# Choice gathers: two completion semaphores per ring slot, and a rolling window of two indirect DMAs in flight

A Trainium2 kernel in raw Bass, reviewed for correctness before it was run.

## The reference

~~~python
import numpy as np
import jax
import jax.numpy as jnp
def _softmax(x, axis=-1):
    return jax.nn.softmax(x, axis=axis)
def _gelu(x):
    return jax.nn.gelu(x, approximate=True)
def _silu(x):
    return jax.nn.silu(x)
def _sigmoid(x):
    return jax.nn.sigmoid(x)
def _layernorm(x, axis=-1, eps=1e-05):
    m = jnp.mean(x, axis=axis, keepdims=True)
    v = jnp.var(x, axis=axis, keepdims=True)
    return (x - m) / jnp.sqrt(v + eps)
def _scatter_add(tgt, idx, src, axis=0):
    return tgt.at[idx].add(src)
def _segment_sum(src, seg, n):
    return jax.ops.segment_sum(src, seg, n)
kernel_name = 'mk_hybrid_d1_jaxref_r8_6d8276'
def setup_inputs(seed: int=0):
    np.random.seed(seed)
    _w = jnp.asarray
    def _L0_attn_a_setup():
        import jax, jax.numpy as jnp
        import numpy as np
        B, T, C = (8, 128, 256)
        def wkv(time_decay, time_first, k, v):
            w = -jnp.exp(time_decay)
            u = time_first
            b, t, c = k.shape
            k_t = jnp.transpose(k, (1, 0, 2))
            v_t = jnp.transpose(v, (1, 0, 2))
            def step(carry, kv):
                p, q, o = carry
                kt, vt = kv
                no = jnp.maximum(o, u + kt)
                A = jnp.exp(o - no)
                Bc = jnp.exp(u + kt - no)
                y = (A * p + Bc * vt) / (A * q + Bc)
                no2 = jnp.maximum(w + o, kt)
                A2 = jnp.exp(w + o - no2)
                B2 = jnp.exp(kt - no2)
                return ((A2 * p + B2 * vt, A2 * q + B2, no2), y)
            init = (jnp.zeros((b, c), k.dtype), jnp.zeros((b, c), k.dtype), jnp.full((b, c), -1e+38, k.dtype))
            _, y = jax.lax.scan(step, init, (k_t, v_t))
            return jnp.transpose(y, (1, 0, 2))
        key = jax.random.key(seed)
        k1, k2, k3, k4, k5 = jax.random.split(key, 5)
        x = jax.random.normal(k1, (B, T, C), dtype=jnp.float32)
        W_rvk = jax.random.normal(k2, (3 * C, C), dtype=jnp.float32) / np.sqrt(C).astype(np.float32)
        W_out = jax.random.normal(k3, (C, C), dtype=jnp.float32) / np.sqrt(C).astype(np.float32)
        time_decay = jax.random.normal(k4, (C,), dtype=jnp.float32) * 0.1
        time_first = jax.random.normal(k5, (C,), dtype=jnp.float32) * 0.1
        return {'x': x, 'W_rvk': W_rvk, 'W_out': W_out, 'time_decay': time_decay, 'time_first': time_first}
    _L0_attn_a_in = _L0_attn_a_setup()
    def _L0_attn_b_setup():
        import jax, jax.numpy as jnp
        import numpy as np
        B, S, HID, QK, H = (2, 256, 256, 256, 16)
        DK, DV = (QK // H, HID // H)
        EPS = 1e-05
        key = jax.random.key(seed)
        ks = jax.random.split(key, 8)
        sd = 1.0 / np.sqrt(HID)
        inp = {'x': jax.random.normal(ks[0], (B, S, HID), jnp.float32), 'wq': jax.random.normal(ks[1], (HID, QK), jnp.float32) * sd, 'bq': jnp.zeros((QK,), jnp.float32), 'wk': jax.random.normal(ks[2], (HID, QK), jnp.float32) * sd, 'bk': jnp.zeros((QK,), jnp.float32), 'wv': jax.random.normal(ks[3], (HID, HID), jnp.float32) * sd, 'bv': jnp.zeros((HID,), jnp.float32), 'wg': jax.random.normal(ks[4], (HID, HID), jnp.float32) * sd, 'bg': jnp.zeros((HID,), jnp.float32), 'wo': jax.random.normal(ks[5], (HID, HID), jnp.float32) * sd, 'bo': jnp.zeros((HID,), jnp.float32), 'gn_w': jnp.ones((HID,), jnp.float32), 'gn_b': jnp.zeros((HID,), jnp.float32), 'gamma': 1.0 - jnp.exp(jnp.linspace(-np.log(32.0), -np.log(512.0), H)).astype(jnp.float32)}
        return inp
    _L0_attn_b_in = _L0_attn_b_setup()
    def _L0_ffn_setup():
        import jax, jax.numpy as jnp
        import numpy as np
        B, T, D = (2, 128, 256)
        E, F, K = (64, 64, 4)
        S, HS = (2, 64 * 4)
        key = jax.random.key(seed)
        ks = jax.random.split(key, 9)
        s = 0.02
        f32 = jnp.float32
        return {'x': jax.random.normal(ks[0], (B, T, D), f32), 'router_w': jax.random.normal(ks[1], (D, E), f32) * s, 'router_bias': jnp.zeros((E,), f32), 'wg': jax.random.normal(ks[2], (E, D, F), f32) * s, 'wu': jax.random.normal(ks[3], (E, D, F), f32) * s, 'wd': jax.random.normal(ks[4], (E, F, D), f32) * s, 'swg': jax.random.normal(ks[5], (S, D, HS), f32) * s, 'swu': jax.random.normal(ks[6], (S, D, HS), f32) * s, 'swd': jax.random.normal(ks[7], (S, HS, D), f32) * s}
    _L0_ffn_in = _L0_ffn_setup()
    _d = {'L0_attn_a_x': _L0_attn_a_in['x'], 'L0_attn_a_W_rvk': _L0_attn_a_in['W_rvk'], 'L0_attn_a_W_out': _L0_attn_a_in['W_out'], 'L0_attn_a_time_decay': _L0_attn_a_in['time_decay'], 'L0_attn_a_time_first': _L0_attn_a_in['time_first'], 'L0_attn_b_wq': _L0_attn_b_in['wq'], 'L0_attn_b_bq': _L0_attn_b_in['bq'], 'L0_attn_b_wk': _L0_attn_b_in['wk'], 'L0_attn_b_bk': _L0_attn_b_in['bk'], 'L0_attn_b_wv': _L0_attn_b_in['wv'], 'L0_attn_b_bv': _L0_attn_b_in['bv'], 'L0_attn_b_wg': _L0_attn_b_in['wg'], 'L0_attn_b_bg': _L0_attn_b_in['bg'], 'L0_attn_b_wo': _L0_attn_b_in['wo'], 'L0_attn_b_bo': _L0_attn_b_in['bo'], 'L0_attn_b_gn_w': _L0_attn_b_in['gn_w'], 'L0_attn_b_gn_b': _L0_attn_b_in['gn_b'], 'L0_attn_b_gamma': _L0_attn_b_in['gamma'], 'L0_ffn_router_w': _L0_ffn_in['router_w'], 'L0_ffn_router_bias': _L0_ffn_in['router_bias'], 'L0_ffn_wg': _L0_ffn_in['wg'], 'L0_ffn_wu': _L0_ffn_in['wu'], 'L0_ffn_wd': _L0_ffn_in['wd'], 'L0_ffn_swg': _L0_ffn_in['swg'], 'L0_ffn_swu': _L0_ffn_in['swu'], 'L0_ffn_swd': _L0_ffn_in['swd']}
    _x0 = _d['L0_attn_a_x']
    _d['L0_attn_a_x'] = jax.random.normal(jax.random.fold_in(jax.random.key(seed), 1), (4, 1024, 256), dtype=_x0.dtype)
    del _x0
    return _d
def reference(L0_attn_a_x, L0_attn_a_W_rvk, L0_attn_a_W_out, L0_attn_a_time_decay, L0_attn_a_time_first, L0_attn_b_wq, L0_attn_b_bq, L0_attn_b_wk, L0_attn_b_bk, L0_attn_b_wv, L0_attn_b_bv, L0_attn_b_wg, L0_attn_b_bg, L0_attn_b_wo, L0_attn_b_bo, L0_attn_b_gn_w, L0_attn_b_gn_b, L0_attn_b_gamma, L0_ffn_router_w, L0_ffn_router_bias, L0_ffn_wg, L0_ffn_wu, L0_ffn_wd, L0_ffn_swg, L0_ffn_swu, L0_ffn_swd):
    def _L0_attn_a_ref(x, W_rvk, W_out, time_decay, time_first):
        import jax, jax.numpy as jnp
        import numpy as np
        B, T, C = (8, 128, 256)
        def wkv(time_decay, time_first, k, v):
            w = -jnp.exp(time_decay)
            u = time_first
            b, t, c = k.shape
            k_t = jnp.transpose(k, (1, 0, 2))
            v_t = jnp.transpose(v, (1, 0, 2))
            def step(carry, kv):
                p, q, o = carry
                kt, vt = kv
                no = jnp.maximum(o, u + kt)
                A = jnp.exp(o - no)
                Bc = jnp.exp(u + kt - no)
                y = (A * p + Bc * vt) / (A * q + Bc)
                no2 = jnp.maximum(w + o, kt)
                A2 = jnp.exp(w + o - no2)
                B2 = jnp.exp(kt - no2)
                return ((A2 * p + B2 * vt, A2 * q + B2, no2), y)
            init = (jnp.zeros((b, c), k.dtype), jnp.zeros((b, c), k.dtype), jnp.full((b, c), -1e+38, k.dtype))
            _, y = jax.lax.scan(step, init, (k_t, v_t))
            return jnp.transpose(y, (1, 0, 2))
        rvk = jnp.einsum('btc,dc->btd', x, W_rvk)
        r, v, k = jnp.split(rvk, 3, axis=-1)
        y = jax.nn.sigmoid(r) * wkv(time_decay, time_first, k, v)
        return jnp.einsum('btc,dc->btd', y, W_out)
    def _L0_attn_b_ref(x, wq, bq, wk, bk, wv, bv, wg, bg, wo, bo, gn_w, gn_b, gamma):
        import jax, jax.numpy as jnp
        import numpy as np
        B, S, HID, QK, H = (2, 256, 256, 256, 16)
        DK, DV = (QK // H, HID // H)
        EPS = 1e-05
        b, s, hid = x.shape
        h = gamma.shape[0]
        dk = wq.shape[1] // h
        dv = hid // h
        q = (x @ wq + bq).reshape(b, s, h, dk).transpose(0, 2, 1, 3)
        k = (x @ wk + bk).reshape(b, s, h, dk).transpose(0, 2, 1, 3)
        v = (x @ wv + bv).reshape(b, s, h, dv).transpose(0, 2, 1, 3)
        idx = jnp.arange(s)
        diff = idx[:, None] - idx[None, :]
        expn = jnp.maximum(diff, 0).astype(x.dtype)
        dmask = jnp.where(diff >= 0, gamma[:, None, None] ** expn, 0.0)
        scores = jnp.einsum('bhnd,bhmd->bhnm', q, k) * dmask
        ret = jnp.einsum('bhnm,bhmv->bhnv', scores, v)
        mean = ret.mean(axis=(2, 3), keepdims=True)
        var = ((ret - mean) ** 2).mean(axis=(2, 3), keepdims=True)
        norm = (ret - mean) * jax.lax.rsqrt(var + EPS)
        norm = norm * gn_w.reshape(h, dv)[None, :, None, :] + gn_b.reshape(h, dv)[None, :, None, :]
        ro = norm.transpose(0, 2, 1, 3).reshape(b, s, hid)
        gate = jax.nn.silu(x @ wg + bg)
        out = gate * ro @ wo + bo
        return out
    def _L0_ffn_ref(x, router_w, router_bias, wg, wu, wd, swg, swu, swd):
        import jax, jax.numpy as jnp
        import numpy as np
        B, T, D = (2, 128, 256)
        E, F, K = (64, 64, 4)
        S, HS = (2, 64 * 4)
        b, t, d = x.shape
        flat = x.reshape(b * t, d)
        n = flat.shape[0]
        logits = flat @ router_w
        scores = jax.nn.softmax(logits, axis=-1)
        _, topk_idx = jax.lax.top_k(logits + router_bias, K)
        topk_scores = jnp.take_along_axis(scores, topk_idx, axis=-1)
        topk_scores = topk_scores / topk_scores.sum(axis=-1, keepdims=True)
        comb = jnp.zeros((n, E), dtype=flat.dtype).at[jnp.arange(n)[:, None], topk_idx].set(topk_scores)
        g = jax.nn.silu(jnp.einsum('nd,edf->nef', flat, wg))
        u = jnp.einsum('nd,edf->nef', flat, wu)
        routed = jnp.einsum('ne,nef,efd->nd', comb, g * u, wd)
        sg = jax.nn.silu(jnp.einsum('nd,sdh->nsh', flat, swg))
        su = jnp.einsum('nd,sdh->nsh', flat, swu)
        shared = jnp.einsum('nsh,shd->nd', sg * su, swd)
        return (routed + shared).reshape(b, t, d)
    x = L0_attn_a_x
    x = x + _L0_attn_a_ref(_layernorm(x, axis=-1), L0_attn_a_W_rvk, L0_attn_a_W_out, L0_attn_a_time_decay, L0_attn_a_time_first)
    x = x + _L0_ffn_ref(_layernorm(x, axis=-1), L0_ffn_router_w, L0_ffn_router_bias, L0_ffn_wg, L0_ffn_wu, L0_ffn_wd, L0_ffn_swg, L0_ffn_swu, L0_ffn_swd)
    x = x + _L0_attn_b_ref(_layernorm(x, axis=-1), L0_attn_b_wq, L0_attn_b_bq, L0_attn_b_wk, L0_attn_b_bk, L0_attn_b_wv, L0_attn_b_bv, L0_attn_b_wg, L0_attn_b_bg, L0_attn_b_wo, L0_attn_b_bo, L0_attn_b_gn_w, L0_attn_b_gn_b, L0_attn_b_gamma)
    x = x + _L0_ffn_ref(_layernorm(x, axis=-1), L0_ffn_router_w, L0_ffn_router_bias, L0_ffn_wg, L0_ffn_wu, L0_ffn_wd, L0_ffn_swg, L0_ffn_swu, L0_ffn_swd)
    return x
_drawn_inputs = setup_inputs
def setup_inputs(seed=0):
    import zlib
    import numpy as np
    out = dict(_drawn_inputs(seed))
    spreads = {'L0_attn_b_bq': (0.0, 0.1),
     'L0_attn_b_bk': (0.0, 0.1),
     'L0_attn_b_bv': (0.0, 0.1),
     'L0_attn_b_bg': (0.0, 0.1),
     'L0_attn_b_bo': (0.0, 0.1),
     'L0_attn_b_gn_w': (1.0, 0.2),
     'L0_attn_b_gn_b': (0.0, 0.1),
     'L0_ffn_router_bias': (0.0, 0.8)}
    factors = {'L0_attn_a_time_decay': 2.845,
     'L0_attn_a_time_first': 3.613,
     'L0_ffn_router_w': 8.0,
     'L0_ffn_wg': 8.0,
     'L0_ffn_wu': 8.0,
     'L0_ffn_wd': 8.0}
    for name, (base, spread) in spreads.items():
        noise = np.random.default_rng([zlib.crc32(name.encode()), seed]).standard_normal(out[name].shape)
        drawn = base * np.exp(spread * noise) if base else spread * noise
        out[name] = jnp.asarray(drawn.astype(out[name].dtype))
    for name, factor in factors.items():
        out[name] = (out[name] * factor).astype(out[name].dtype)
    return out
~~~

## The kernel before

This version passed the check below.

Parts that the change does not touch are left out, as marked.

~~~python
from contextlib import ExitStack
import concourse.bass as bass
from concourse import mybir
P = 128
F32 = mybir.dt.float32
BF16 = mybir.dt.bfloat16
I32 = mybir.dt.int32
U32 = mybir.dt.uint32
ALU = mybir.AluOpType
ACT = mybir.ActivationFunctionType
AX_X = mybir.AxisListType.X
EPS = 1e-5
class Arena:
    def __init__(self, tensor, floats):
        self.tensor, self.floats, self.at = tensor, floats, 0
    def take(self, *shape, at=None):
        n = 1
        for s in shape:
            n *= s
        start = self.at if at is None else at
        assert start + n <= self.floats, (start, n, self.floats)
        if at is None:
# ... lines 23 to 31 left out
class Sems:
# ... lines 33 to 35 left out
    def __call__(self, name):
        if name not in self.known:
            self.known[name] = self.nc.alloc_semaphore(name=f"{self.phase}_{name}")
# ... lines 39 to 42 left out
class Chain:
    def __init__(self, engine, sem, per_turn=0, turn=0, before=0):
        self.engine, self.sem, self.n = engine, sem, 0
        self.base = per_turn * turn + before
    def step(self, instruction):
        self.n += 1
# ... lines 49 to 58 left out
def time_mix(nc, k, x, w_rvk, w_out, time_decay, time_first):
    B, T, C = x.shape
    TB = T // P
    CH = C // P
    N = 512
    BLK = N // P
    HALVES = B * T // N
    UNITS = HALVES * CH
    RING = 4
    R_MIN = 36.0
    assert T == 2 * N and CH == 2 and BLK == 4 and 2 * C == N
    arena = k.arena
    arena.at = 0
# ... lines 72 to 99 left out
    xv = x.rearrange("b (h t p) c -> (b h) p t c", p=P, t=BLK)
    def place(n):
        return n // (2 * CH), n // CH % 2, n % CH
    with ExitStack() as ctx:
        sem = Sems(nc, ctx, "mix")
        rkv = [[ctx.enter_context(nc.psum_tensor(f"mix_{g}{c}", [P, N], F32)) for g in "kvr"] for c in range(2)]
        banks = [ctx.enter_context(nc.psum_tensor(f"mix_{g}", [P, N], F32)) for g in ("tp", "op")]
        block = ctx.enter_context(nc.Block())
        def sums(engine, steps, n):
            b, h, c = place(n)
            i, before = n % RING, slice(h * N, (h + 1) * N)
            engine.wait_ge(sem("pq_ready"), n + 1)
            engine.wait_ge(sem("exp1"), n + 1)
            engine.tensor_tensor(num[:, i, :], wa[:, i, :], p[:, b % 2, c, before], ALU.mult)
            steps.step(engine.tensor_tensor(wa[:, i, :], wa[:, i, :], q[:, b % 2, c, before], ALU.mult))
            steps.step(engine.tensor_tensor(vs[:, i, :], wb[:, i, :], vs[:, i, :], ALU.mult))
            steps.settled()
# ... lines 117 to 129 left out
        def _(act):
# ... lines 131 to 142 left out
            def exps(n):
                c, i = place(n)[2], n % RING
                _, pv, pr = rkv[n % 2]
                act.wait_ge(sem("k_free"), n + 1)
# ... lines 147 to 164 left out
            def invert(n):
                i = n % RING
                if n < UNITS - 1:
                    act.wait_ge(sem("sums_ready"), n + 1)
                else:
                    act.wait_ge(sem("last_sums"), 1)
                steps.link(act.activation(wa[:, i, :], wa[:, i, :], ACT.Ln))
# ... lines 172 to 185 left out
            for n in range(UNITS + 2):
                if n >= 2:
                    invert(n - 2)
                if n % 2 == 0 and 2 <= n // 2 + 1 < HALVES:
                    copy_transposes(n // 2 + 1)
                if n + 1 < UNITS:
                    exps(n + 1)
                if n % 2 == 0 and n // 2 + 2 < HALVES:
                    normalise(n // 2 + 2)
        @block.tensor
        def _(pe):
# ... lines 197 to 220 left out
            def output(g):
                pe.wait_ge(sem("y_ready"), CH * (g + 1))
                for i, bank in enumerate(banks):
                    pe.wait_ge(sem("tp_read"), CH * min(g + 3, HALVES - 1) + i + 1)
                    if g:
                        pe.wait_ge(sem("op_read"), CH * (g - 1) + i + 1)
# ... lines 227 to 237 left out
            for n in range(UNITS + 3):
                if n + 2 < UNITS:
                    project(n + 2)
                if n % 2 == 1 and (n + 3) // 2 < HALVES:
                    transposes((n + 3) // 2)
                if n % 2 == 0 and n >= 4:
                    output((n - 4) // 2)
        @block.gpsimd
        def _(pool):
# ... lines 247 to 255 left out
            for n in range(UNITS):
                if n < UNITS - 1:
                    sums(pool, steps, n).then_inc(sem("sums_ready"), 1)
                if n % 2 == 0 and n // 2 + 3 < HALVES:
                    power(n // 2 + 3)
        @block.vector
        def _(dve):
            dve.memset(r_min, R_MIN).then_inc(sem("setup"), 1)
            for c in range(CH):
                dve.memset(o[:, c, 0:1], -1e38).then_inc(sem("setup"), 1)
                for turn in range(2):
                    dve.memset(p[:, turn, c, 0:1], 0.0).then_inc(sem("setup"), 1)
                    dve.memset(q[:, turn, c, 0:1], 0.0).then_inc(sem("setup"), 1)
            SETUP = 1 + 5 * CH
            steps = Chain(dve, sem("steps"))
# ... lines 271 to 282 left out
                steps.settled()
                for j in range(BLK):
                    steps.step(dve.bn_aggr(moments[:, g, j, :], stats[:, g, j, :]))
                steps.settled()
                steps.step(dve.tensor_scalar(rstd[:, g], moments[:, g, :, 1], EPS, None, ALU.add))
                steps.link(dve.tensor_scalar(offset[:, g], moments[:, g, :, 0], -1.0, None, ALU.mult))
                dve.sem_inc(sem("var_ready"), 1)
            def differences(n):
                _, h, c = place(n)
                before, after = slice(h * N, (h + 1) * N), slice(h * N + 1, (h + 1) * N + 1)
                pk = rkv[n % 2][0]
                dve.wait_ge(sem("k_ready"), n + 1)
                steps.link(dve.tensor_tensor_scan(o[:, c, after], fall[:, c:c + 1].to_broadcast([P, N]), pk[:, :],
                                                  o[:, c, h * N:h * N + 1], ALU.add, ALU.max))
                dve.scalar_tensor_tensor(delta[:, n % RING, :], pk[:, :], decay[:, c:c + 1], o[:, c, before],
                                         ALU.add, ALU.subtract).then_inc(sem("k_free"), 1)
            def states(n):
                b, h, c = place(n)
                i, after, start = n % RING, slice(h * N + 1, (h + 1) * N + 1), slice(h * N, h * N + 1)
                dve.wait_ge(sem("exp2"), n + 1)
                dve.wait_ge(sem("v_ready"), n + 1)
                steps.step(dve.tensor_tensor(bv2, b2[:, i, :], rkv[n % 2][1][:, :], ALU.mult))
                steps.step(dve.tensor_tensor_scan(q[:, b % 2, c, after], a2[:, i, :], b2[:, i, :], q[:, b % 2, c, start],
                                                  ALU.mult, ALU.add))
                dve.wait_ge(sem("steps"), steps.n - 1)
                dve.sem_inc(sem("v_free"), 1)
                steps.link(dve.tensor_tensor_scan(p[:, b % 2, c, after], a2[:, i, :], bv2, p[:, b % 2, c, start],
                                                  ALU.mult, ALU.add))
                dve.sem_inc(sem("pq_ready"), 1)
            def outputs(n):
                dve.wait_ge(sem("inverse"), n + 1)
                dve.tensor_tensor(yt[:, n // CH % 2, n % CH, :], num[:, n % RING, :], wa[:, n % RING, :], ALU.mult)\
                    .then_inc(sem("y_ready"), 1)
            def add_output(g):
                for j in range(2):
                    dve.wait_ge(sem("op_full"), 2 * g + j + 1)
                    tiles = k.res[:, BLK * g + 2 * j:BLK * g + 2 * j + 2, :]
                    dve.tensor_tensor(tiles, tiles, banks[j][:, :].rearrange("p (j c) -> p j c", c=C), ALU.add)\
                        .then_inc(sem("op_read"), 1)
            statistics(0)
            leads()
            statistics(1)
            statistics(2)
            differences(0)
            for n in range(UNITS + 4):
                if n + 1 < UNITS:
                    differences(n + 1)
                if n % 2 == 1 and (n + 5) // 2 < HALVES:
                    statistics((n + 5) // 2)
                if n < UNITS:
                    states(n)
                if n % 2 == 1 and n >= 5:
                    add_output((n - 5) // 2)
                if 2 <= n < UNITS + 2:
                    outputs(n - 2)
                if n == UNITS - 1:
                    sums(dve, steps, n).then_inc(sem("last_sums"), 1)
            dve.wait_ge(sem("op_read"), 2 * HALVES)
class Slots:
    TAIL = 8
    NOWHERE = 32768
    def __init__(self, nc, tokens, width, experts, choices):
        self.tiles = tokens * choices // P + experts
        self.pairs = tokens * choices
        assert self.pairs <= self.NOWHERE
        self.x = [nc.dram_tensor(f"slots_x{turn}", (self.tiles * P, width + tail), F32, kind="Internal").ap()
                  for turn, tail in ((1, 0), (2, self.TAIL))]
        self.y = nc.dram_tensor("slots_y", (self.tiles * P, width), F32, kind="Internal").ap()
        self.y_of = nc.dram_tensor("pairs_y", (self.pairs, width), F32, kind="Internal").ap()
        self.expert = nc.dram_tensor("slots_expert", (self.tiles,), I32, kind="Internal").ap()
class Choices:
    def __init__(self, k, sem, ring, transfers, first=0):
        self.k, self.sem, self.ring, self.transfers, self.first = k, sem, ring, transfers, first
        self.G, self.K = ring.shape[1], ring.shape[2]
    def free(self, engine, t):
        if t - self.first >= self.G:
            engine.wait_ge(self.sem("added"), 2 * self.K * ((t - self.first - self.G) // 2 + 1))
    def gather(self, pool, t, apart=False):
        self.free(pool, t)
        for i in range(self.K):
            pool.indirect_dma_start(out=self.ring[:, t % self.G, i, :], in_=self.k.slots.y, out_offset=None,
                                    in_offset=bass.IndirectOffsetOnAxis(ap=self.k.slot[:, t, i:i + 1], axis=0))\
                .then_inc(self.sem(f"in{t % self.G}"), 16)
            if apart and i % 2 == 1:
                pool.wait_ge(self.sem(f"in{t % self.G}"), 16 * (self.K * ((t - self.first) // self.G) + i + 1))
    def load(self, sp, t):
        self.free(sp, t)
        rows = self.k.slots.y_of.rearrange("(t p i) d -> t p i d", p=P, i=self.K)
        sp.dma_start(self.ring[:, t % self.G], rows[t]).then_inc(self.sem(f"in{t % self.G}"), 16)
    def add_pair(self, dve, pair, turn, place):
        for i in range(self.K):
            self.add_part(dve, pair, turn, place, i)
    def add_part(self, dve, pair, turn, place, i):
        k = self.k
        for j in range(2):
            if i == 0:
                dve.wait_ge(self.sem(f"in{place + j}"), 16 * self.transfers * turn + 16 * self.transfers)
            else:
                dve.wait_ge(self.sem("added"), 2 * self.K * (pair - self.first // 2) + 2 * i + j - 1)
            tile = one_tile(k.res, 2 * pair + j)
            weight = k.gate[:, bass.ds(2 * pair + j, 1), i:i + 1].rearrange("p o i -> p (o i)")
            dve.scalar_tensor_tensor(tile, self.ring[:, place + j, i, :], weight, tile, ALU.mult, ALU.add)\
                .then_inc(self.sem("added"), 1)
    def settled(self, dve, pairs):
        dve.wait_ge(self.sem("added"), 2 * self.K * (pairs - self.first // 2))
def experts(nc, k, phase, turn, scatters, early, sum_tiles, router_w, router_bias, w_gu, w_d, sw_gu, sw_d, out=None):
    NT, D = k.res.shape[1], k.res.shape[2]
    E = router_w.shape[1]
    F = w_d.shape[1]
    K = 4
    KH = D // P
    BLK = 4
    N = BLK * P
    NB = NT // BLK
    SH = sw_d.shape[0] // P
    NX = k.slots.tiles
    slots = k.slots
    x_slots = slots.x[scatters]
    FB = early
    FFN_LATER = range(FB, NB)
    W = x_slots.shape[1]
    arena = k.arena
    arena.at = 0
    TRING, LRING, HRING = 4, 3, SH + 2
    xn = arena.take(NT, W)
    XN_END = arena.at
    sgu = arena.take(KH, 2 * SH * P)
    SGU_END = arena.at
    chosen = arena.take(BLK * E // 2).bitcast(BF16)
    biased = arena.take(BLK, E)
    place = arena.take(BLK, E)
    newer = arena.take(BLK, E)
    picked = arena.take(BLK * K, E)
    ends = arena.take(NB, E)
    hot = [arena.take(BLK * K * E // 2).bitcast(BF16).rearrange("p (t e) -> p t e", e=E) for _ in range(LRING)]
    logit = [arena.take(BLK, E) for _ in range(LRING)]
    xnt = [arena.take(KH, N)]
    assert arena.at <= E * D
    wd = arena.take(E, D, at=0)
    arena.at = E * D
    wgu = arena.take(KH, E, 2 * F)
    slot, gate = k.slot, k.gate
    expert_row = arena.take(NX).bitcast(I32)
    at_experts = arena.at
    rstd = arena.take(NB, BLK)
    offset = arena.take(NB, BLK)
    if FFN_LATER:
        at_experts = arena.at
    count = arena.take(2, E)
    over = arena.take(E).bitcast(I32)
    rows = arena.take(2, E).bitcast(I32)
    fresh = arena.take(E)
    since = arena.take(E)
    shift = arena.take(E)
    place_of = arena.take(E)
    rows_of = arena.take(E)
    moved = arena.take(E)
    slot_f = arena.take(BLK * K)
    row = arena.take(BLK * K).bitcast(I32)
    within = arena.take(BLK * K).bitcast(I32)
    odd = arena.take(BLK * K).bitcast(I32)
    gate_max = arena.take(NT)
    gate_sum = arena.take(NT)
    tile_no = arena.take(2)
    tile_expert = arena.take(2)
    tile_expert_i = arena.take(2).bitcast(I32)
    sd = arena.take(SH, D)
    rw = arena.take(KH, E)
    bias = arena.take(BLK, E)
    stats = arena.take(BLK, 6)
    moments = arena.take(NB, BLK, 2)
    best = arena.take(BLK, 8)
    which = arena.take(BLK, 8).bitcast(U32)
    choices_of = arena.take(BLK, K)
    xnt += [arena.take(KH, N) for _ in range(TRING - 1)]
    sg = arena.take(2, N)
    sht = arena.take(HRING, N)
    assert arena.at <= k.ZERO_AT
    arena.at = at_experts
    XRING, XTRING, YRING, RING = (8, 2, 4, 8) if scatters else (6, 3, 4, 8)
# ... lines 463 to 476 left out
    G = 8
    if sum_tiles:
# ... lines 479 to 484 left out
        GRING, LATE_HRING = 3, 2 * SH
# ... lines 486 to 488 left out
    AHEAD = 3
    LANDED = 16 * BLK * K
    WD_LOADS = NB + 2
    assert 1 <= FB < NB - AHEAD + 2
    with ExitStack() as ctx:
        sem = Sems(nc, ctx, phase)
        wide = [ctx.enter_context(nc.psum_tensor(f"{phase}_wide{i}", [P, 2, N], F32)) for i in range(2)]
        narrow = [ctx.enter_context(nc.psum_tensor(f"{phase}_narrow{i}", [P, N], F32)) for i in range(4)]
# ... lines 497 to 502 left out
        def tp_of(n, h):
            return narrow[1][:, :] if n == 0 and h else tp
        handed = {"slots": sem("slots_handed"), "y": sem("y_handed")}
        def hand_over(engine, what):
            engine.sem_inc(handed[what], 1)
            engine.wait_ge(handed[what], 5)
        def route_sync(sp):
# ... lines 510 to 516 left out
            def load_down(first, end):
                sp.dma_start(wd[0:F, first:end], w_d[first:end].rearrange("e f d -> f e d")).then_inc(k.wd_in, 16)
            assert XN_END % D == 0 and SGU_END % D == 0
            for n in range(NB):
                if n == NB - 2:
# ... lines 522 to 692 left out
        def route_gpsimd(pool):
# ... lines 694 to 709 left out
            pool.wait_ge(k.slots_zeroed, 16 * k.ZEROINGS * (1 + scatters))
            pool.wait_ge(sem("tables"), 2 if scatters else 1)
            for n in range(NB):
                pool.wait_ge(sem("xn_done"), BLK * (n + 1))
# ... lines 714 to 726 left out
        def route_vector(dve):
# ... lines 728 to 743 left out
            def choose(n):
# ... lines 745 to 755 left out
                steps.settled()
                choice = xn[:, BLK * n:BLK * (n + 1), D:D + K] if scatters else choices_of
                steps.link(dve.tensor_copy(choice, which[:, :, 0:K]))
                steps.link(dve.tensor_tensor(by_choice,
# ... lines 760 to 765 left out
            def slots_of(n):
# ... lines 767 to 769 left out
                if n == 0:
                    steps.step(dve.tensor_copy(place, ranks[:, 0:BLK, :]))
                    steps.link(dve.tensor_copy(count[:, now], ranks[:, BLK, :]))
                else:
                    steps.step(dve.tensor_tensor(place, ranks[:, 0:BLK, :], place_of.unsqueeze(1).to_broadcast(over_tiles),
                                                 ALU.add))
                    steps.link(dve.tensor_tensor(count[:, now], ranks[:, BLK, :], count[:, old], ALU.add))
                dve.sem_inc(sem("ranks_read"), 1)
                steps.link(dve.tensor_scalar(over, count[:, now], float(P - 1), None, ALU.add))
                steps.link(dve.tensor_scalar(rows[:, now], over, -P, None, ALU.bitwise_and))
                if n == 0:
                    steps.link(dve.tensor_tensor_scan(ends[:, n], k.ones_f[:, 0:E], rows[:, now], 0.0, ALU.mult, ALU.add))
                    steps.link(dve.tensor_tensor(shift, ends[:, n], rows[:, now], ALU.subtract))
                    steps.link(dve.tensor_tensor(place, place, shift.unsqueeze(1).to_broadcast(over_tiles), ALU.add))
                else:
                    steps.link(dve.tensor_tensor(fresh, rows[:, now], rows[:, old], ALU.subtract))
                    steps.link(dve.tensor_tensor_scan(ends[:, n], k.ones_f[:, 0:E], fresh, ends[:, n - 1, E - 1:E],
                                                      ALU.mult, ALU.add))
                    steps.step(dve.tensor_tensor(newer, place, rows_of.unsqueeze(1).to_broadcast(over_tiles), ALU.is_ge))
                    steps.link(dve.tensor_tensor(since, ends[:, n], rows[:, now], ALU.subtract))
                    steps.link(dve.tensor_tensor(moved, since, shift, ALU.subtract))
                    steps.link(dve.tensor_tensor(newer, newer, moved.unsqueeze(1).to_broadcast(over_tiles), ALU.mult))
                    steps.link(dve.tensor_tensor(place, place, newer, ALU.add))
                by_choice = hot[n % LRING].rearrange("p (t i) e -> p t i e", i=K)
                steps.link(dve.tensor_tensor(picked.rearrange("p (t i) e -> p t i e", i=K), by_choice,
                                             place.unsqueeze(2).to_broadcast([P, BLK, K, E]), ALU.mult))
                steps.link(dve.tensor_reduce(slot_f, picked, AX_X, ALU.add))
                steps.link(dve.tensor_copy(row, slot_f))
# ... lines 798 to 806 left out
                steps.step(dve.tensor_tensor(place_of, count[:, now], shift, ALU.add))
                steps.link(dve.tensor_tensor(rows_of, rows[:, now], shift, ALU.add))
            def pick_gates(n):
                by_choice = hot[n % LRING].rearrange("p (t i) e -> p t i e", i=K)
# ... lines 811 to 827 left out
            def name_pages():
                HALF = NX // 2
# ... lines 830 to 891 left out
        NP = NX // 2
        HIDDEN, DOWN = 2, 4
        Y_LANDED = 32 if scatters else 16
# ... lines 895 to 906 left out
        def experts_sync(sp):
# ... lines 908 to 921 left out
            if scatters:
                for n in range(XRING, NP):
                    load(n)
            else:
                for s in range(NP + DOWN):
                    if s + XRING < NP:
                        load(s + XRING)
                    if s >= DOWN:
                        store(s - DOWN)
                for place in range(YRING):
                    sp.wait_ge(exp_sem(f"y_out{place}"), Y_LANDED * NP // YRING)
            hand_over(sp, "y")
        def experts_tensor(pe):
# ... lines 935 to 954 left out
            def down(n):
# ... lines 956 to 960 left out
                for j in range(2):
                    rows = slice(j * F, (j + 1) * F)
                    last = pe.matmul(y_ps[n % 2][:, j, 0:D], ht[rows, n % 3, j * P:(j + 1) * P],
                                     wd_pair[rows, n % 3, :], start=True, stop=True)
                last.then_inc(exp_sem("y_full"), 1)
            for s in range(NP + DOWN):
# ... lines 967 to 976 left out
        def experts_scalar(act):
# ... lines 978 to 989 left out
            def stage_down(n):
                if n == 0:
                    act.wait_ge(k.wd_in, 16 * WD_LOADS * turn)
                if n % RING == 0:
                    load_experts(mybir.EngineType.Activation, held, n)
                if n >= 3:
                    act.wait_ge(exp_sem("y_full"), n - 2)
                for j in range(0 if scatters else 1, 2):
                    act.activation(wd_pair[j * F:(j + 1) * F, n % 3, :], down_of(held[n][j]), ACT.Copy)\
                        .then_inc(exp_sem(f"wd_ready{j}"), 1)
# ... lines 1000 to 1011 left out
        def experts_gpsimd(pool):
            if scatters:
                for n in range(NP):
# ... lines 1015 to 1017 left out
                    for j in range(2):
                        pool.indirect_dma_start(
# ... lines 1020 to 1022 left out
                            .then_inc(exp_sem(f"y_out{n % YRING}"), 16)
                for place in range(YRING):
                    pool.wait_ge(exp_sem(f"y_out{place}"), Y_LANDED * NP // YRING)
                hand_over(pool, "y")
                return
# ... lines 1028 to 1035 left out
            def stage_down(n):
                if n == 0:
                    pool.wait_ge(k.wd_in, 16 * WD_LOADS * turn)
                if n >= 3:
                    pool.wait_ge(exp_sem("y_full"), n - 2)
# ... lines 1041 to 1049 left out
        def experts_vector(dve):
# ... lines 1051 to 1088 left out
            for s in range(HIDDEN, NP + DOWN + 1):
                if s > DOWN:
                    keep_y(s - DOWN - 1)
                if scatters and s < NP:
                    gate_up(s)
                    if s % 2:
# ... lines 1095 to 1103 left out
        late_up_ps = [up_ps[0], up_ps[1], narrow[3][:, :]]
        choices = Choices(k, sum_sem, chosen_y, 1 if scatters else K)
        PAIRS = BLK // 2
        LATE = len(FFN_LATER)
        SUMMED = sum_tiles // 2
# ... lines 1109 to 1122 left out
        def sum_tensor(pe):
# ... lines 1124 to 1150 left out
            if LATE:
                for m in range(min(2, LATE)):
                    for h in range(KH):
                        transposes(m, h)
# ... lines 1155 to 1216 left out
        def sum_vector(dve):
# ... lines 1218 to 1227 left out
            def add_down(m, half):
# ... lines 1229 to 1231 left out
                dve.tensor_tensor(tiles, tiles, down_ps[:, :, :], ALU.add).then_inc(sum_sem("down_read"), 1)
            assert FB == 6 and PAIRS == 2
            if scatters:
                for pair in range(SUMMED):
# ... lines 1236 to 1240 left out
                    if 9 <= pair <= 11:
                        add_down((pair - 8) // 2, (pair - 8) % 2)
            else:
                assert SUMMED == 4
                add_choices(0)
# ... lines 1246 to 1284 left out
def retention(nc, k, w_qk, w_vg, w_o, b_q, b_k, b_vg, b_o, gn_w, gn_b, gamma, batches, zeroes):
    B = batches
    NT, D = k.res.shape[1], k.res.shape[2]
    TB = NT // B
    HEADS = gamma.shape[0]
    DH = D // HEADS
    CH = D // P
    HC = HEADS // CH
    GR = 4
    BLK = 4
    N = BLK * P
    T = TB * P
    H = TB // BLK
    COUNT = float(T * DH)
    assert DH * 2 * GR == P and H == 2 and CH == 2
    arena = k.arena
    arena.at = 0
# ... lines 1302 to 1322 left out
    qm = arena.take(CH, 2, T)
    parity = arena.take(2)
    bias_m = arena.take(CH, 2)
    values = arena.take(TB, HEADS // 2, 3 * DH)
# ... lines 1327 to 1332 left out
    W = 3 * P + 1
# ... lines 1334 to 1342 left out
    G = 4
    chosen_y = arena.take(G, k.gate.shape[2], D)
    assert arena.at <= k.ZERO_AT
    powers_dram = nc.dram_tensor("gamma_powers", (HEADS, W), F32, kind="Internal").ap()
    with ExitStack() as ctx:
        sem = Sems(nc, ctx, "ret")
        choices = Choices(k, sem, chosen_y, k.gate.shape[2], first=TB)
        def bank(name):
            return ctx.enter_context(nc.psum_tensor(f"ret_{name}", [P, N], F32))
# ... lines 1352 to 1358 left out
        LOADS = 4
        TP_TURN = TB + H
        def tp_chunks(b):
            return H + TP_TURN * b
        def tp_project(b, h, first):
            return h if first else H + TP_TURN * (b - 1) + TB + h
        UP_TURN = TB - 1
        PJ_T = 3 * CH
        PJ_USES = PJ_T + BLK // 2
# ... lines 1368 to 1373 left out
        RT_TURN = TB + 2 + TB // 2
        block = ctx.enter_context(nc.Block())
        @block.sync
        def _(sp):
            def rows(dst, src, width, loaded):
                sp.dma_start(dst, src.rearrange("(o n) -> o n", o=1).to_broadcast([P, width])).then_inc(loaded, 16)
            def column(dst, src, loaded):
# ... lines 1381 to 1389 left out
            column(bias_t[:, 2], b_vg[D:2 * D], sem("w_vg"))
            rows(bias_v, b_vg[0:D], D, sem("w_vg"))
            sp.wait_ge(sem("powers"), 1)
            sp.dma_start(powers_dram, powers[0:HEADS, :]).then_inc(sem("powers_out"), 16)
# ... lines 1394 to 1405 left out
            column(gnb, gn_b, sem("w_o"))
            rows(bias_o, b_o, D, sem("w_o"))
            PAIRS = NT // 2
            for pair in range(TB // 2, PAIRS) if zeroes else ():
                sp.wait_ge(sem("added"), 2 * choices.K * (pair + 1 - TB // 2))
                k.zero_slots(sp, 2, range(k.ZEROINGS * (pair - TB // 2) // (PAIRS - TB // 2),
                                          k.ZEROINGS * (pair + 1 - TB // 2) // (PAIRS - TB // 2)))
        @block.tensor
        def _(pe):
            def transpose_x(b, h, first=False):
                pe.wait_ge(sem("tp_read"), tp_project(b, h, first) + 1)
                for c in range(CH):
                    for j in range(BLK):
                        if c == 0:
                            pe.wait_ge(sem("xn_ready"), TB * b + BLK * h + j + 1)
                        last = pe.transpose(tpx[c][:, j * P:(j + 1) * P], xn[:, BLK * h + j, c * P:(c + 1) * P],
                                            k.ident[:, :])
                    last.then_inc(sem("tp_full") if c == 0 else sem("tx_full"), 1)
            def project(b, h, uses):
                pe.wait_ge(sem("xnt_ready"), CH * (H * b + h + 1))
                for m in uses:
                    if m < 2:
                        pe.wait_ge(sem("pjv_read"), pjv_project(b, h) + m + 1)
                    else:
                        pe.wait_ge(sem("pjt_read"), pjt_project(b, h) + m - 1)
                    if m < PJ_T:
                        weights = wqk[:, :, m * P:(m + 1) * P] if m < 2 * CH else wvg[:, :, D + (m - 2 * CH) * P:][:, :, 0:P]
                        for c in range(CH):
                            last = pe.matmul(pj[m % 2][:, :], weights[:, c], xnt[:, h, c, :], start=c == 0, stop=c == CH - 1)
                    else:
                        for i in range(2):
                            j = 2 * (m - PJ_T) + i
# ... lines 1438 to 1441 left out
            def chunks(b):
# ... lines 1443 to 1464 left out
                for j in range(TB):
# ... lines 1466 to 1471 left out
                    for c in range(CH):
                        for g in range(GR):
                            if c == 0:
                                pe.wait_ge(sem("sc_read"), GR * (TB * b + j) + g + 1)
                            rows = slice(2 * DH * g, 2 * DH * (g + 1))
                            last = pe.matmul(sc[g][:, 2 * c * P:2 * (c + 1) * P].rearrange("p (q n) -> p q n", q=2),
                                             kt[rows, c, here], qm[rows, c, :, here], start=True, stop=True)
                            if c == CH - 1:
                                last.then_inc(sem("sc_full"), 1)
# ... lines 1481 to 1491 left out
            def group_sum(b, i):
                pe.wait_ge(sem("rt_read"), RT_TURN * b + TB + i + 1)
                pe.wait_ge(sem("row_sums") if i == 0 else sem("squared"), (b + 1) if i == 0 else CH * (b + 1))
                pe.matmul(rt[:, 0:CH], blocks, sums[:, i, :], start=True, stop=True).then_inc(sem("rt_full"), 1)
            def output(b):
# ... lines 1497 to 1536 left out
        def _(act):
# ... lines 1538 to 1554 left out
            def add_bias(b, h, uses):
                for m in uses:
                    act.wait_ge(sem("pj_full"), pj_project(b, h) + m + 1)
                    bias = bias_t[:, m // CH, m % CH:m % CH + 1]
                    if m < CH:
                        for par in range(2):
                            act.activation(qm[:, m, par, h * N:(h + 1) * N], pj[m % 2][:, :], ACT.Identity,
                                           bias=bias_m[:, m, par:par + 1], scale=parity[:, par:par + 1])
                    if m < 2 * CH:
                        dst = (qst if m < CH else kt)[:, m % CH, h * N:(h + 1) * N]
                        act.activation(dst, pj[m % 2][:, :], ACT.Identity, bias=bias).then_inc(sem("pjt_read"), 1)
                    else:
                        act.activation(gates[:, m % CH, bass.ds(T * b + h * N, N)], pj[m % 2][:, :], ACT.Silu, bias=bias)\
                            .then_inc(sem("pjt_read"), 1)
# ... lines 1569 to 1575 left out
            def chunks(b, last_one=False):
                for j in range(TB):
                    keep_keys(b, j)
                    if j:
                        keep_output(b, j - 1)
                    if j >= TB - 2 and not last_one:
                        normalise(b + 1, 0, range(2 * (j - TB + 2), 2 * (j - TB + 2) + 2))
                keep_output(b, TB - 1)
# ... lines 1584 to 1590 left out
            for h in range(H):
                normalise(0, h)
                copy_xt(0, h, first=True)
                act.wait_ge(sem("parity"), 1)
                act.wait_ge(sem("w_qk"), 16 * LOADS)
                add_bias(0, h, range(2 * CH))
# ... lines 1597 to 1613 left out
        def _(pool):
# ... lines 1615 to 1657 left out
            for t in range(2):
                choices.gather(pool, TB + t, apart=True)
            pool.wait_ge(sem("decay"), 16 * 4 * CH)
            for h in range(H):
# ... lines 1662 to 1665 left out
            def gather(b, tiles):
                for t in tiles:
                    choices.gather(pool, TB * b + t, apart=True)
            for b in range(B - 1):
                add_output_bias(b)
                gather(b + 1, range(4 if b else 2, 6))
                layernorm_power(H * (b + 1))
                gather(b + 1, range(6, TB))
# ... lines 1674 to 1688 left out
        def _(dve):
# ... lines 1690 to 1715 left out
            def keep_values(b, h):
                for m in range(PJ_T, PJ_USES):
                    dve.wait_ge(sem("pj_full"), pj_project(b, h) + m + 1)
                    for i in range(2):
                        t = BLK * h + 2 * (m - PJ_T) + i
                        place = values[:, t].rearrange("p g (s d) -> p g s d", d=DH)[:, :, 0:3:2, :]
                        last = dve.tensor_tensor(place, pj[m % 2][:, i * D:(i + 1) * D].rearrange("p (g s d) -> p g s d", s=2, d=DH),
                                                 bias_v.rearrange("p (g s d) -> p g s d", s=2, d=DH), ALU.add)
                    last.then_inc(sem("pjv_read"), 1)
            def chunk(b, j, meanwhile=()):
                steps = Chain(dve, sem("state_steps"), 1 + 2 * (TB - 1), b, 0 if j == 0 else 1 + 2 * j)
                if j == 0:
                    steps.step(dve.memset(state[:, 0], 0.0))
# ... lines 1729 to 1783 left out
            dve.wait_ge(sem("blocks"), 3)
            c.link(dve.tensor_reduce(parity, blocks.rearrange("p (g q d) -> p q g d", q=2, d=DH)[:, :, :, 0], AX_X, ALU.add))
            dve.wait_ge(sem("w_qk"), 16 * LOADS)
            for m in range(CH):
                c.step(dve.tensor_scalar(bias_m[:, m], parity, bias_t[:, 0, m:m + 1], None, ALU.mult))
            c.settled()
            dve.sem_inc(sem("parity"), 1)
            dve.wait_ge(sem("gamma"), 16)
            c.step(dve.memset(powers[0:HEADS, 0:P], 0.0))
# ... lines 1793 to 1811 left out
            def chunks(b, last_one=False):
                parts = [(0, 1), (2, 3), (4, 5), (6,), (7,)] + [()] * (TB - 5)
                for j in range(TB):
                    chunk(b, j, () if last_one else parts[j])
                    if j == 4 and not last_one:
                        statistics(b + 1, 0)
            dve.wait_ge(sem("w_o"), 16 * LOADS)
# ... lines 1819 to 1837 left out
class Kept:
    CONSTS = 7
    def __init__(self, nc, ctx):
        def sb(name, shape, dt):
            return ctx.enter_context(nc.sbuf_tensor(name, shape, dt))
# ... lines 1843 to 1850 left out
        self.const_made = ctx.enter_context(nc.semaphore("const_made"))
        self.const_ready = ctx.enter_context(nc.semaphore("const_ready"))
# ... lines 1853 to 1856 left out
        self.wd_in = ctx.enter_context(nc.semaphore("wd_in"))
        self.slots_zeroed = ctx.enter_context(nc.semaphore("slots_zeroed"))
# ... lines 1859 to 1861 left out
        self.zero = self.arena.take(4 * (256 + Slots.TAIL), at=self.ZERO_AT)
    def zero_slots(self, sp, turn, parts):
        sp.wait_ge(self.const_ready, self.CONSTS)
        x = self.slots.x[turn - 1]
        rows = x.rearrange("(n p r) d -> n p (r d)", p=P, r=4)
        for n in parts:
            sp.dma_start(rows[n], self.zero[:, 0:4 * x.shape[1]]).then_inc(self.slots_zeroed, 16)
    def make_constants(self, pool):
        made = self.const_made
# ... lines 1871 to 1893 left out
def kernel(**inputs):
# ... lines 1895 to 1899 left out
    D = g[a + "x"].shape[-1]
# ... lines 1901 to 1927 left out
    aps = {n: nc.dram_tensor(n, v.shape, mybir.dt.from_np(v.dtype), kind="ExternalInput").ap()
           for n, v in arrays.items()}
    out = nc.dram_tensor("out", arrays["x"].shape, F32, kind="ExternalOutput").ap()
# ... lines 1931 to 1933 left out
~~~

## The change

The gathers that fetch each token's four chosen expert rows used to run in pairs: two indirect DMAs were issued, then GpSimd waited for both before it issued more. The new version keeps a rolling window. Before DMA n it waits only for DMA n-2, so one transfer can still be moving while the next is issued. Each ring slot gets one semaphore for even choices and one for odd choices, so spaced gathers never have two DMAs outstanding on one semaphore. The VectorE side waits for both semaphores before it adds a tile.

~~~diff
--- before.py
+++ after.py
@@ -359,25 +359,30 @@
             engine.wait_ge(self.sem("added"), 2 * self.K * ((t - self.first - self.G) // 2 + 1))
     def gather(self, pool, t, apart=False):
         self.free(pool, t)
         for i in range(self.K):
+            before = self.K * (t - self.first) + i - 2
+            if apart and before >= 0:
+                turn, place = divmod(before // self.K, self.G)
+                pool.wait_ge(self.sem(f"in{(self.first + place) % self.G}_{i % 2}"),
+                             16 * (self.K // 2 * turn + before % self.K // 2 + 1))
             pool.indirect_dma_start(out=self.ring[:, t % self.G, i, :], in_=self.k.slots.y, out_offset=None,
                                     in_offset=bass.IndirectOffsetOnAxis(ap=self.k.slot[:, t, i:i + 1], axis=0))\
-                .then_inc(self.sem(f"in{t % self.G}"), 16)
-            if apart and i % 2 == 1:
-                pool.wait_ge(self.sem(f"in{t % self.G}"), 16 * (self.K * ((t - self.first) // self.G) + i + 1))
+                .then_inc(self.sem(f"in{t % self.G}_{i % 2}"), 16)
     def load(self, sp, t):
         self.free(sp, t)
         rows = self.k.slots.y_of.rearrange("(t p i) d -> t p i d", p=P, i=self.K)
-        sp.dma_start(self.ring[:, t % self.G], rows[t]).then_inc(self.sem(f"in{t % self.G}"), 16)
+        sp.dma_start(self.ring[:, t % self.G], rows[t]).then_inc(self.sem(f"in{t % self.G}_0"), 16)
     def add_pair(self, dve, pair, turn, place):
         for i in range(self.K):
             self.add_part(dve, pair, turn, place, i)
     def add_part(self, dve, pair, turn, place, i):
         k = self.k
         for j in range(2):
             if i == 0:
-                dve.wait_ge(self.sem(f"in{place + j}"), 16 * self.transfers * turn + 16 * self.transfers)
+                for parity in range(min(self.transfers, 2)):
+                    transfers = self.transfers // 2 if self.transfers > 1 else 1
+                    dve.wait_ge(self.sem(f"in{place + j}_{parity}"), 16 * transfers * turn + 16 * transfers)
             else:
                 dve.wait_ge(self.sem("added"), 2 * self.K * (pair - self.first // 2) + 2 * i + j - 1)
             tile = one_tile(k.res, 2 * pair + j)
             weight = k.gate[:, bass.ds(2 * pair + j, 1), i:i + 1].rearrange("p o i -> p (o i)")
~~~

## The check

The check is the build for the chip, then a run in the instruction-level simulator with its race detector on. The run must end, and the outputs must be finite and agree with the reference within bounds. The ways it can end:

A. it passes
B. a data race: two accesses to the same memory (SBUF, PSUM or DRAM) that nothing orders, a PSUM bank conflict among them
C. a semaphore race: a wait that different increments can meet, or an increment or clear that is not ordered with a wait and can change what the wait sees
D. deadlock or hang: instructions wait on each other for ever, whether the build finds the cycle, the simulator stops, or the run times out
E. NaN or inf turns up in an output or on the way
F. wrong values: finite, but they differ from the reference by more than the check allows
G. a read of memory that was never written or still holds another tile's data, or an access out of bounds
H. the build refuses the kernel: no space, an operand or instruction that the hardware rules do not allow, or a check of the builder such as low-precision accumulation
I. the chip stops the program with an error

## The review, before the run

**Which semaphore and value the rolling wait names.** For tile t and choice i, `before = self.K * (t - self.first) + i - 2` is the running number of the DMA two places earlier. K is 4, so its parity equals `i % 2`. Its tile is `first + before // K`. Its slot is that tile modulo G, which `(self.first + place) % self.G` gives.

Retention has first = 8 and G = 4:
- t=8, i=0 and 1: `before` is negative, so there is no wait.
- t=8, i=2: `before` = 0, `in0_0` >= 16, which is tile 8 choice 0.
- t=12, i=0: `before` = 14, `divmod(3, 4)` = (0, 3), `in3_0` >= 16*(0+1+1) = 32. Tile 11 choice 2 is the second increment there.
- t=12, i=2: `before` = 16, (1, 0), `in0_0` >= 16*(2+0+1) = 48. Tile 12 choice 0 is the third increment there.

`before % self.K // 2` groups from the left, as needed.

**Semaphore ambiguity.** The skill page "DMA: Bandwidth & Descriptors" warns that two DMAs in flight on one semaphore can fill a partial count between them. With `apart=True`, choice 2 is issued only after choice 0 has landed, and choice 3 only after choice 1. The next use of the slot is G tiles later, after the old tile's last two DMAs were waited for by tile t+1. Each partial wait can therefore be met by one DMA only. Without `apart`, two DMAs may share a semaphore, but the only wait is for the full 32 per turn.

**VectorE counts.**
- Gathered tiles: each parity receives K/2 = 2 increments of 16 per turn. The wait is `16 * transfers * turn + 16 * transfers` with `transfers` = 2, so 32, 64 and so on, for both parities.
- Loaded tiles (`transfers` = 1): `load` increments `in{slot}_0` once, and `min(self.transfers, 2)` makes the loop visit parity 0 only, for 16 per turn.
- The new locals in `add_part` do not shadow its `turn` or `place`.

**Ring reuse.** `free` still waits for `added` to reach all 2K adds of the old pair before a slot is overwritten. VectorE makes those adds after both parity waits, so the next turn's increments are ordered after the old waits.

**What the removed trailing wait might have protected.** GpSimd can now go on to `add_output_bias` or `layernorm_power` with up to two gathers moving.
- Those DMAs write `ring`, which VectorE reads only after its own waits.
- They read `k.slot` and `slots.y`. `zero_slots` in retention writes `slots.x`, not `slots.y`. The next routing and expert phase is a later Block.
- VectorE must consume every gathered tile before the phase's additions finish, so no DMA or increment is left over at its end.

**Deadlock.** Each wait concerns a DMA issued earlier on the same queue, provided tiles are gathered consecutively. `free` depends on tiles t-G and its pair partner, both issued before t when G = 4. The new waits are weaker than the old ones. Retention's visible calls run 8, 9, then 10 to 13, then 14, 15. For b >= 1 the visible range starts at 4, so tiles 16 to 19 must be gathered in an elided line. A four-slot ring makes any other order implausible.

**Least trusted place.** The elided code deserves the least trust. A remaining direct use of the old name `in{slot}` would hang. The semaphore pool is the other concern: retention gains 4 names, and the gathering expert phase gains 8 if its elided `G = 8` ring is fully used. The skill overview gives the 256 hardware semaphores on the core, of which some are reserved. The phases use dozens each, so a few more should fit, but the total cannot be counted here.

**Numerics and layout.** The gathered rows, destinations, offsets, gate weights and order of adds are unchanged. Both waits precede the first read of a tile, so no unwritten ring bytes are read.

Chances: A 85%, B 3%, C 4%, D 3%, E 0.5%, F 1%, G 0.5%, H 2.5%, I 0.5%.

Forecast: A.

## The result

The version passed the check. It also gave the right result on a Trainium2 chip.

## An earlier try

An earlier version of this change failed with a semaphore race:

~~~text
SemaphoreRace: Pool (I-13248) waits for semaphore $146 ret_in0 >= 16, which can be met by Pool (I-13242) (incremented it to 16) and also by Pool (I-13245) (incremented it to 32): on hardware the wait may pass after either.
~~~

From that version to this one:

~~~diff
--- before.py
+++ after.py
@@ -354,35 +354,40 @@
     def __init__(self, k, sem, ring, transfers, first=0):
         self.k, self.sem, self.ring, self.transfers, self.first = k, sem, ring, transfers, first
         self.G, self.K = ring.shape[1], ring.shape[2]
     def free(self, engine, t):
         if t - self.first >= self.G:
             engine.wait_ge(self.sem("added"), 2 * self.K * ((t - self.first - self.G) // 2 + 1))
     def gather(self, pool, t, apart=False):
         self.free(pool, t)
         for i in range(self.K):
+            before = self.K * (t - self.first) + i - 2
+            if apart and before >= 0:
+                turn, place = divmod(before // self.K, self.G)
+                pool.wait_ge(self.sem(f"in{(self.first + place) % self.G}_{i % 2}"),
+                             16 * (self.K // 2 * turn + before % self.K // 2 + 1))
             pool.indirect_dma_start(out=self.ring[:, t % self.G, i, :], in_=self.k.slots.y, out_offset=None,
                                     in_offset=bass.IndirectOffsetOnAxis(ap=self.k.slot[:, t, i:i + 1], axis=0))\
-                .then_inc(self.sem(f"in{t % self.G}"), 16)
-            if apart and i:
-                pool.wait_ge(self.sem(f"in{t % self.G}"), 16 * (self.K * ((t - self.first) // self.G) + i))
+                .then_inc(self.sem(f"in{t % self.G}_{i % 2}"), 16)
     def load(self, sp, t):
         self.free(sp, t)
         rows = self.k.slots.y_of.rearrange("(t p i) d -> t p i d", p=P, i=self.K)
-        sp.dma_start(self.ring[:, t % self.G], rows[t]).then_inc(self.sem(f"in{t % self.G}"), 16)
+        sp.dma_start(self.ring[:, t % self.G], rows[t]).then_inc(self.sem(f"in{t % self.G}_0"), 16)
     def add_pair(self, dve, pair, turn, place):
         for i in range(self.K):
             self.add_part(dve, pair, turn, place, i)
     def add_part(self, dve, pair, turn, place, i):
         k = self.k
         for j in range(2):
             if i == 0:
-                dve.wait_ge(self.sem(f"in{place + j}"), 16 * self.transfers * turn + 16 * self.transfers)
+                for parity in range(min(self.transfers, 2)):
+                    transfers = self.transfers // 2 if self.transfers > 1 else 1
+                    dve.wait_ge(self.sem(f"in{place + j}_{parity}"), 16 * transfers * turn + 16 * transfers)
             else:
                 dve.wait_ge(self.sem("added"), 2 * self.K * (pair - self.first // 2) + 2 * i + j - 1)
             tile = one_tile(k.res, 2 * pair + j)
             weight = k.gate[:, bass.ds(2 * pair + j, 1), i:i + 1].rearrange("p o i -> p (o i)")
             dve.scalar_tensor_tensor(tile, self.ring[:, place + j, i, :], weight, tile, ALU.mult, ALU.add)\
                 .then_inc(self.sem("added"), 1)
     def settled(self, dve, pairs):
         dve.wait_ge(self.sem("added"), 2 * self.K * (pairs - self.first // 2))
 def experts(nc, k, phase, turn, scatters, early, sum_tiles, router_w, router_bias, w_gu, w_d, sw_gu, sw_d, out=None):
~~~

## Which parts matter

Each of these was run through the same check:

- the change without its part at lines 363 to 367 (from `pool.indirect_dma_start(out=self.ring[:, t % self.G, i, :], in_=self.k`) of the kernel before: deadlocked ("DeadlockException: Deadlock detected! / simulate(): machine quiescent with 21 timeline(s) still parked — deadlock: /   core 0 I-11447: parked on SemWait { wait: SyncWait { sync_type: semaphore, id: 181, ant_name: Some("moe1_sum_in0_0"), wait_mode: sem_ge_imm, wait_value: Some(32), wait_reg: None }, receive_overhead_ns: 11 }")
- the change without its part at lines 371 to 371 (from `sp.dma_start(self.ring[:, t % self.G], rows[t]).then_inc(self.sem(f"in`) of the kernel before: deadlocked ("DeadlockException: Deadlock detected! / simulate(): machine quiescent with 33 timeline(s) still parked — deadlock: /   core 0 I-15264: parked on SemWait { wait: SyncWait { sync_type: semaphore, id: 142, ant_name: Some("moe2_sum_added"), wait_mode: sem_ge_imm, wait_value: Some(8), wait_reg: None }, receive_overhead_ns: 0 }")
- the change without its part at lines 379 to 379 (from `dve.wait_ge(self.sem(f"in{place + j}"), 16 * self.transfers * turn + 1`) of the kernel before: deadlocked ("DeadlockException: Deadlock detected! / simulate(): machine quiescent with 33 timeline(s) still parked — deadlock: /   core 0 I-11447: parked on SemWait { wait: SyncWait { sync_type: semaphore, id: 189, ant_name: Some("moe1_sum_in0"), wait_mode: sem_ge_imm, wait_value: Some(64), wait_reg: None }, receive_overhead_ns: 7 }")

## Why

**The rolling wait on GpSimd is the riskiest place.** With `before = self.K * (t - self.first) + i - 2` and K = 4, DMA n waits for DMA n-2, which has the same parity. Retention has first = 8 and G = 4.
- Tile 8, i = 2 gives `before` = 0: `in0_0` >= 16. Choice 0 is the only DMA issued on that semaphore so far.
- Tile 9, i = 0 gives `before` = 2: `in0_0` >= 32. Choice 2 was issued only after choice 0 had landed.
- Tile 12, i = 2 gives `before` = 16: `in0_0` >= 48. Choice 0 of tile 12 is the third increment of 16.

So at most one DMA is outstanding on a semaphore at each partial wait.

**The earlier try decides why two names are needed.** It kept one semaphore per slot and, after issuing choice i, waited for `16 * (self.K * ((t - self.first) // self.G) + i)`. In retention the value 16 on `ret_in0` arises only at t = 8, i = 1. Just two DMAs on that semaphore precede this wait, choices 0 and 1, and both may be moving. The tool says the wait "can be met by Pool (I-13242) (incremented it to 16) and also by Pool (I-13245) (incremented it to 32)". A count of 16 therefore did not say which had landed. The kernel before avoided this by waiting for the whole pair.

**The increments and the VectorE waits must use the same names and sums.** A gathered tile puts 2 × 16 on each parity, and `add_part` waits for 32 more per turn on both. A loaded tile puts 16 on `_0` only, and `min(self.transfers, 2)` visits only that one. Three runs with a part left out show the dependence on the names:
- With the gather part left out, increments go to the old name. VectorE's first `add_part` wait precedes its adds and needs `moe1_sum_in0_0` at 32. Nothing increments it: the tool shows that wait parked.
- With the `add_part` part left out, the gathers raise the split names, and the first VectorE wait needs `moe1_sum_in0` at 64, which nothing raises.
- With the `load` part left out, SP's loads raise the old name. VectorE's wait on parity 0 stands before its first add, so it never passes. The wait shown is on `moe2_sum_added` at 8. `add_part` itself yields no 8 (6 is the last value of pair 0, 9 the first of pair 1). `free` yields 8 for the first reused pair, and `settled` would for one pair; the message does not say which is parked.

Each is a wait whose increment never comes, not a wrong order among correct increments.

**Reuse of ring slots.** `free` makes the issuer wait for all 2K adds of the old pair. Those adds follow VectorE's waits on both parities, so increments of the next turn cannot reach a semaphore before the old full wait has passed. The GpSimd waits on the old turn precede the new DMAs on the same queue.

**The last two DMAs.** No rolling wait in `gather` covers them, but the `add_part` waits for the full count on both parities do.

**Slips, not run.** Naming `in{t % self.G}` in the rolling wait would make tile 9, i = 0 wait on its own slot before any DMA had been issued there. Dropping parity 1 from `add_part` would take away VectorE's direct wait for the DMAs of choices 1 and 3; for the second tile of a pair, no other wait in `gather` or `add_part` orders the read of choice 3 after its DMA.

**Not settled.** No run leaves out only the rolling wait, so nothing shows that this window is needed for a pass. No timing is shown. Some gather calls lie in lines left out; the pass covers them without showing their order.

## On a chip

This version also gave the right result on a Trainium2 chip, but one right run does not cover every completion timing. The Trainium skill, page "DMA: Bandwidth & Descriptors", says that a DMA's increment of 16 arrives in pieces from separate engines, and that two DMAs sharing a semaphore left stale partitions in one chip test. The split names together with the rolling waits guard the partial waits against exactly that, by the code.

## The review in hindsight

The forecast of A was right. The step that decided it was: "With `apart=True`, choice 2 is issued only after choice 0 has landed, and choice 3 only after choice 1." From this followed that "Each partial wait can therefore be met by one DMA only", which is the property the earlier try lacked. The review tested it with numbers at tiles 8 and 12, including the change of turn.

It also counted the increments against the waits separately for gathered and loaded tiles. The runs with a part left out confirm that both paths depend on those names; no run changes a sum alone.

Its least trusted place, a leftover use of the old name in the lines left out, was a fair doubt: a mismatch of names did deadlock in all three of those runs. The pass closes it for the final version. The consecutive order of the retention gathers was inferred in part, and the review said so. No real flaw shows.

## What to carry to other kernels

When a wait for a whole batch of DMAs becomes a rolling wait, list which DMAs can be outstanding on the semaphore at that wait. If two can, a partial count does not say which one landed; give each in-flight place its own semaphore, or wait for the full count of all DMAs issued on it, and check that any later DMA on that semaphore is issued only after the wait has passed or after its issuer has itself waited for the counted DMAs. When a semaphore is split or renamed, change every producer and every consumer together, and recount each variant of the transfer, because one missed side can leave a wait that nothing meets.
